# A change to a kernel

A Trainium2 kernel in raw Bass. Each change is traced through the code before it is run; then its result is given, and at the end why.

## The inputs

From the reference program:

~~~python
kernel_name = 'mk_adaln_ffn_d2_seqx_r8_9b0f8c'
~~~

The reference program's inputs, by name, type and shape:

~~~text
x: float32 [64, 32, 512]
cond_128: float32 [64, 128]
fside_S_0: float32 [32]
L0_cond_W0: float32 [128, 128]
L0_cond_b0: float32 [128]
L0_cond_W1: float32 [128, 128]
L0_cond_b1: float32 [128]
L0_cond_W2: float32 [128, 8]
L0_cond_b2: float32 [8]
L0_cond_weight: float32 [8, 32, 32, 1]
L0_cond_bias_k: float32 [8, 32]
L0_ffn_gate_w: int32 [512, 1792]
L0_ffn_gate_z: int32 [4, 1792]
L0_ffn_gate_s: float32 [4, 1792]
L0_ffn_up_w: int32 [512, 1792]
L0_ffn_up_z: int32 [4, 1792]
L0_ffn_up_s: float32 [4, 1792]
L0_ffn_down_w: int32 [1792, 512]
L0_ffn_down_z: int32 [14, 512]
L0_ffn_down_s: float32 [14, 512]
L1_cond_weight: float32 [32, 8, 9]
L1_cond_c_weight: float32 [32, 128]
L1_ffn_gate: float32 [8, 16]
L1_ffn_kernel: float32 [512, 512]
L1_ffn_bias: float32 [512]
L1_ffn_lora_A: float32 [16, 32, 512]
L1_ffn_lora_B: float32 [16, 512, 32]
L1_ffn_lora_A_shared: float32 [32, 512]
L1_ffn_lora_B_shared: float32 [512, 32]
~~~

## The kernel

This version passes the check below. Parts that the changes do not touch are left out, as marked.

~~~python
from contextlib import ExitStack
import concourse.bass as bass
from concourse import mybir
F32 = mybir.dt.float32
F32R = mybir.dt.float32r
I32 = mybir.dt.int32
ALU = mybir.AluOpType
ACT = mybir.ActivationFunctionType
AX = mybir.AxisListType
P = 128
B, S, H = 64, 32, 512
I = 1792
G = H // P
IT = I // P
TOK = 512
TB = B * S // TOK
BB = TOK // S
UNITS = TB * IT
PH = 4
C = H // P
KX = 8
NL, R = 16, 32
GB = 8
QB = 4
NQ = B // QB
BANKS = 8
LAG = 2
HBUF = LAG + 1
SLOTS = 4
AHEAD = 4
AGG_AT = (1, 3, 5)
MIX_AT = 8
WOVEN = {UNITS - 2: 2, UNITS - 1: 3, UNITS: 3}
LORA_A_AT, LORA_B_AT = (1, 2), (4, 6)
START = dict(w0=128, emb=B, b0=1, w1=128, b1=1, w2=KX, b2=KX, cw=128, fside=1)
CONV_W = 3 * P
KEEP = dict(ident=128, delta=32, wmix=2 * 32, gate=4 * GB, sgu=IT * 2 * G, sd=C * IT, bias=C, bk=32, sha=PH * R)
def spans(widths):
    at, out = 0, {}
    for name, w in widths.items():
        out[name] = (at, at + w)
        at += w
    return out, at
START_AT, START_W = spans(START)
KEEP_AT, KEEP_W = spans(KEEP)
def second_layer():
    out = []
    def add(engine, *tile):
        out.append((tile, engine))
# ... lines 50 to 67 left out
def ring_order():
    out = []
    def add(engine, *tile):
        out.append((tile, engine))
    def zero(it, kind):
        add("act" if kind == 2 else "dve", "zero", it, kind)
    start_codes = [(it, kind) for it in range(AHEAD) for kind in range(3)]
    def codes(n):
        for _ in range(min(n, len(start_codes))):
            zero(*start_codes.pop(0))
    add("act", "hid", 0)
    add("act", "hid", 1)
    add("act", "logit")
    add("dve", "ctx")
    codes(2)
    add("dve", "att")
    codes(3)
    add("act", "agg", 0)
    codes(4)
    for c in range(G):
        add("dve", "mix", 0, c)
        codes(1)
    codes(3 * AHEAD)
    second = second_layer()
    for u in range(UNITS + LAG):
        tb, it = divmod(u, IT)
        for g in range(G):
            prep = u + AHEAD < IT
            if u < UNITS:
                add("act" if g == 0 else "dve", "gate", u, g)
                if g == 2 and tb + 1 < TB and MIX_AT < it <= MIX_AT + G:
                    add("dve", "mix", tb + 1, it - MIX_AT - 1)
                if g == 1 and prep:
                    zero(u + AHEAD, 0)
                add("act" if g == 0 else "dve", "up", u, g)
                if g in (1, 2) and prep:
                    zero(u + AHEAD, g)
            if u >= LAG:
                add("act", "down", u - LAG, g)
            if g == 0 and u in AGG_AT:
                add("act", "agg", AGG_AT.index(u) + 1)
        out += [second.pop(0) for _ in range(WOVEN.get(u, 0))]
    return out + second
def ffn_block_kernel(nc, start, keep, conv, codes, zeros, x_rows, x_phase, k_raw, lora_a, lora_b, shared_b, out):
    ring = ring_order()
    place = {tile: n for n, (tile, _) in enumerate(ring)}
    turns = {"act": 0, "dve": 0}
# ... lines 115 to 118 left out
    with ExitStack() as ctx:
        def sb(name, shape, dt=F32):
            return ctx.enter_context(nc.sbuf_tensor(name, shape, dt))
        def sem(name):
            return ctx.enter_context(nc.semaphore(name))
        psum = ctx.enter_context(nc.psum_tensor("psum", [P, BANKS, 512], F32))
# ... lines 125 to 131 left out
        blocks = sb("blocks", [P, BB // 4, P])
        load = sb("load", [P, 5120])
        agg = sb("agg", [P, TB * 4, S])
        abr = sb("abr", [64, TOK], F32R)
        convw = sb("convw", [P, 2, 3 * P], F32R)
        kc = sb("kc", [P, KEEP_W])
        onesr = sb("onesr", [64, P], F32R)
        identr = sb("identr", [P, P], F32R)
        ones = sb("ones", [1, B])
        attrep = sb("attrep", [P, 2, B])
        att_t = sb("att_t", [KX, B])
        ctxb = sb("ctxb", [P, B])
        soft = sb("soft", [B, 4 + KX])
        silu_warm = sb("silu_warm", [1, 1])
        def kept(name, rows=P):
            a, b = KEEP_AT[name]
            return kc[0:rows, a:b]
# ... lines 149 to 151 left out
        sgu = kept("sgu").rearrange("p (t k g) -> p t k g", t=IT, k=2)
        sd = kept("sd").rearrange("p (c t) -> p c t", c=C)
        ident = kept("ident")
        acc_f = acc[:, :, :, :].rearrange("p a b t -> p (a b t)")
        def first(name, rows=P):
            a, b = START_AT[name]
            return acc_f[0:rows, a:b]
        att_wide = acc_f[0:B, 1024:1280]
        zeros_i = acc_f[0:3 * IT, 1280:1792].bitcast(I32)
        def abf(tb):
            return acc_f[0:KX, 1280:1792] if tb == 0 else load[0:KX, 4096:4608]
        hid_t = acc_f[:, 1792:1920].rearrange("p (n b) -> p n b", n=2)
        zeros_r = wgu_v[0:3 * IT, IT - 1, 1, :, :].rearrange("p g i -> p (g i)")
        stage = load[:, 0:2048].rearrange("p (s n) -> p s n", s=SLOTS)
        xrow = load[:, 2048:4096].rearrange("p (t h) -> p t h", t=4)
        chooser = load[:, 4096:5120].rearrange("p (k n) -> p k n", k=2)
        conv_f = agg[:, 4:16, :].rearrange("p n o -> p (n o)")
        k_f = load[:, 0:2048]
        la_f = load[:, 2048:4096].rearrange("p (k n) -> p k n", k=4)
        lb_f = la_f
        shb_f = acc_f[64:96, 0:512]
        cin = wgu[:, 0:2080].rearrange("p (s h b m) -> p s h b m", s=2, h=2, b=QB)
        kr = wgu[:, 2080:6176].rearrange("p (h k c m) -> p h k c m", h=2, k=PH, c=C)
        ar = wgu[:, 6176:9248].rearrange("p (h k t r) -> p h k t r", h=2, k=PH, t=TB)
        br = wgu[0:96, 9248:13344].rearrange("p (h t c m) -> p h t c m", h=2, t=TB, c=C)
# ... lines 177 to 185 left out
        codes_in = [sem(f"codes_in{s}") for s in range(SLOTS)]
        rows_in = sem("rows_in")
        resid_in = [sem(f"resid_in{t}") for t in range(TB)]
        k_in, la_in, lb_in, shb_in = sem("k_in"), sem("la_in"), sem("lb_in"), sem("shb_in")
        stored = [sem(f"stored{i}") for i in range(3)]
        filled = sem("filled")
        freed = {"act": sem("freed_act"), "dve": sem("freed_dve")}
# ... lines 193 to 195 left out
        warm = sem("warm")
        negmax_ready, exp_ready = sem("negmax_ready"), sem("exp_ready")
        dve_chain = sem("dve_chain")
        att_ready = sem("att_ready")
        chooser_ready = sem("chooser_ready")
        abf_ready = sem("abf_ready")
        ab_hi, ab_lo = sem("ab_hi"), sem("ab_lo")
        conv_hi, conv_lo = sem("conv_hi"), sem("conv_lo")
# ... lines 204 to 212 left out
        sh_hi, sh_lo = sem("sh_hi"), sem("sh_lo")
        gsel_ready = sem("gsel_ready")
        def bank(*tile):
            return psum[:, place[tile] % BANKS, :]
        def is_filled(eng, *tile):
            eng.wait_ge(filled, place[tile] + 1)
        def is_freed(eng, *tile):
            engine, count = freed_at[place[tile]]
            eng.wait_ge(freed[engine], count)
        def choose(eng, tb):
            if tb:
                is_filled(eng, "agg", tb - 1)
            for k in range(2):
                a = attrep[:, k, tb * BB:(tb + 1) * BB].unsqueeze(2).to_broadcast([P, BB, S])
                d = kept("delta").unsqueeze(1).to_broadcast([P, BB, S])
                last = eng.tensor_tensor(chooser[:, k, :].rearrange("p (b i) -> p b i", b=BB), a, d, ALU.mult)
            last.then_inc(chooser_ready, 1)
        def bias(eng, tb):
            if tb == 1:
                is_filled(eng, "agg", TB - 1)
            if tb > 1:
                eng.wait_ge(ab_lo, tb)
            a = att_t[:, tb * BB:(tb + 1) * BB].unsqueeze(2).to_broadcast([KX, BB, S])
            b = kept("bk", KX).unsqueeze(1).to_broadcast([KX, BB, S])
            eng.tensor_tensor(abf(tb).rearrange("k (b o) -> k b o", b=BB), a, b, ALU.mult)\
               .then_inc(abf_ready, 1)
        def bias_lo(eng, tb):
            eng.wait_ge(ab_hi, tb + 1)
            eng.tensor_tensor(abr[32:32 + KX, :], abf(tb), abr[0:KX, :], ALU.subtract)\
               .then_inc(ab_lo, 1)
# ... lines 243 to 246 left out
        def _(sp):
            def load_codes(it):
                for n in range(3 * it, 3 * it + 3):
                    if n >= SLOTS:
                        last_it, last_kind = divmod(n - SLOTS, 3)
                        if last_kind == 2:
                            sp.wait_ge(down_float, last_it + 1)
                        else:
                            is_freed(sp, "zero", last_it, last_kind)
                    sp.dma_start(stage[:, n % SLOTS, :].bitcast(I32), codes[n]).then_inc(codes_in[n % SLOTS], 16)
            def load_rows(tb):
                if tb:
                    sp.wait_ge(filled, place[("mix", tb - 1, G - 1)] + 1)
                sp.dma_start(xrow, x_rows[tb]).then_inc(rows_in, 16)
            sp.dma_start(acc_f[:, 0:START_W], start).then_inc(start_in, 16)
            sp.dma_start(kc[:, :], keep).then_inc(keep_in, 16)
            load_codes(0)
            load_rows(0)
            load_codes(1)
            sp.dma_start(conv_f, conv).then_inc(conv_in, 16)
            for it in range(2, IT):
                load_codes(it)
                if it == 4:
                    sp.dma_start(resid[:, 0:BB, :, :], x_phase[:, 0:BB]).then_inc(resid_in[0], 16)
                if it == 9:
                    load_rows(1)
            for tb in range(1, TB):
                sp.dma_start(resid[:, tb * BB:(tb + 1) * BB, :, :],
                             x_phase[:, tb * BB:(tb + 1) * BB]).then_inc(resid_in[tb], 16)
            for tb in range(2, TB):
                load_rows(tb)
            sp.wait_ge(filled, place[("mix", TB - 1, G - 1)] + 1)
            sp.dma_start(k_f, k_raw).then_inc(k_in, 16)
            sp.dma_start(la_f, lora_a).then_inc(la_in, 16)
            sp.wait_ge(hid_lo, UNITS)
            sp.dma_start(shb_f, shared_b).then_inc(shb_in, 16)
            is_filled(sp, "lora_a", PH - 1)
            sp.dma_start(lb_f, lora_b).then_inc(lb_in, 16)
            for n in range(TB * C):
                tb, c = divmod(n, C)
                is_freed(sp, "lin", tb, c)
                sp.dma_start(out[tb, c], staged[:, n % 3, :]).then_inc(stored[n % 3], 16)
            for s in range(3):
                sp.wait_ge(stored[s], 16 * len(range(s, TB * C, 3)))
        @block.tensor
        def _(pe):
            def claim(*tile):
                n = place[tile]
                if n >= BANKS:
                    engine, count = freed_at[n - BANKS]
                    pe.wait_ge(freed[engine], count)
                return psum[:, n % BANKS, :]
            def spread_zeros(it, kind):
                t = claim("zero", it, kind)
                if kind == 2:
                    pe.wait_ge(down_float, it + 1)
                    pe.matmul(t, identr[:, :], wd_v[:, it, :, :].rearrange("p a b -> p (a b)"),
                              start=True, stop=False)
                r = kind * IT + it
                pe.matmul(t, identr[0:3 * IT, r:r + 1].to_broadcast([3 * IT, P]), zeros_r,
                          start=(kind < 2), stop=True).then_inc(filled, 1)
            def aggregate(tb):
                t = claim("agg", tb)
                pe.wait_ge(chooser_ready, tb + 1)
                for n in range(4):
                    for k in range(2):
                        last = pe.matmul(t[:, n * S:(n + 1) * S], chooser[:, k, n * P:(n + 1) * P],
                                         kept("wmix").rearrange("p (k o) -> p k o", k=2)[:, k, :],
                                         start=(k == 0), stop=(k == 1))
                last.then_inc(filled, 1)
            def mix(tb, c):
                t = claim("mix", tb, c)
                if c == 0:
                    if tb == 0:
                        pe.wait_ge(memsets, 4)
                    pe.wait_ge(rows_in, 16 * (tb + 1))
                    pe.wait_ge(ab_lo, tb + 1)
                    pe.wait_ge(blocks_ready, tb + 1)
                pe.matmul(t, onesr[:, :], abr[:, :], start=True, stop=False)
                for n in range(4):
                    last = pe.matmul(t[:, n * P:(n + 1) * P], xrow[:, n, c * P:(c + 1) * P],
                                     blocks[:, n, :], start=False, stop=(n == 3))
                last.then_inc(filled, 1)
            def project(u, kind, g):
                tb, it = divmod(u, IT)
# ... lines 332 to 394 left out
            THREE = ((0, 0), (0, 1), (1, 0))
# ... lines 396 to 426 left out
            for (kind, *at), _ in ring:
                if kind == "hid" and at[0] == 0:
                    pe.wait_ge(start_in, 16)
                    pe.matmul(claim("hid", 0)[:, 0:B], first("w0"), first("emb"),
                              start=True, stop=True).then_inc(filled, 1)
                elif kind == "hid":
                    is_freed(pe, "hid", 0)
                    pe.matmul(claim("hid", 1)[:, 0:B], first("w1"), hid_t[:, 0, :],
                              start=True, stop=True).then_inc(filled, 1)
                elif kind == "logit":
                    t = claim("logit")[0:B, 0:KX]
                    is_freed(pe, "hid", 1)
                    pe.wait_ge(memsets, 1)
                    pe.matmul(t, hid_t[:, 1, :], first("w2"), start=True, stop=False)
                    pe.matmul(t, ones[:, :], first("b2", 1), start=False, stop=True).then_inc(filled, 1)
                elif kind == "ctx":
                    pe.matmul(claim("ctx")[:, 0:B], first("cw"), first("emb"),
                              start=True, stop=True).then_inc(filled, 1)
                elif kind == "att":
                    t = claim("att")
                    pe.wait_ge(att_ready, 1)
                    pe.wait_ge(keep_in, 16)
                    for k in range(2):
                        pe.transpose(t[:, k * B:(k + 1) * B], att_wide[:, k * P:(k + 1) * P], ident[0:B, 0:B])
                    pe.transpose(t[0:KX, 2 * B:3 * B], att_wide[:, 0:KX * R:R], ident[0:B, 0:B])\
                      .then_inc(filled, 1)
                elif kind == "zero":
                    if at == [0, 0]:
                        pe.wait_ge(zeros_ready, 1)
                    spread_zeros(*at)
                elif kind == "agg":
                    aggregate(*at)
                elif kind == "mix":
                    mix(*at)
                elif kind == "gate":
# ... lines 462 to 481 left out
        def _(act):
            act.dma_start(zeros_i, zeros).then_inc(zeros_in, 16)
            act.wait_ge(memsets, 1)
            act.activation(soft[0:1, 3:4], ones[0:1, 0:1], ACT.Gelu).then_inc(warm, 1)
            act.wait_ge(start_in, 16)
            def bias_hi(tb):
                act.wait_ge(abf_ready, tb + 1)
                act.wait_ge(memsets, 4)
                if tb:
                    act.wait_ge(filled, place[("mix", tb - 1, G - 1)] + 1)
                act.activation(abr[0:KX, :], abf(tb), ACT.Copy).then_inc(ab_hi, 1)
            def mixed_hi(tb, c):
                is_filled(act, "mix", tb, c)
                act.activation(mixed_v[:, tb % 2, 0, c, :], bank("mix", tb, c), ACT.Copy).then_inc(mix_hi, 1)
            def silu(u):
                is_freed(act, "gate", u, G - 1)
                g = acc[:, u % 2, 0, :]
                act.activation(g, g, ACT.Silu).then_inc(silu_done, 1)
            def first_group(u, kind):
                name = ("gate", "up")[kind]
                is_filled(act, name, u, 0)
                if u >= 2:
                    act.wait_ge(hid_lo, u - 1)
                act.activation(acc[:, u % 2, kind, :], bank(name, u, 0), ACT.Copy,
                               scale=sgu[:, u % IT, kind, 0:1]).then_inc(freed["act"], 1)
            def product_hi(u):
                act.wait_ge(prod_done, u + 1)
                act.activation(hid[:, u % HBUF, 0, :], acc[:, u % 2, 1, :], ACT.Copy).then_inc(hid_hi, 1)
            def scale_down(u, c):
                n = u * C + c
                is_filled(act, "down", u, c)
                if n >= 3:
                    act.wait_ge(added, n - 2)
                act.activation(part[:, n % 3, :], bank("down", u, c), ACT.Copy,
                               scale=sd[:, c, u % IT:u % IT + 1]).then_inc(freed["act"], 1)
            def down_to_float(it):
                n = 3 * it + 2
                act.wait_ge(codes_in[n % SLOTS], 16 * (n // SLOTS + 1))
                act.activation(wd_v[:, it, :, :].rearrange("p a b -> p (a b)"),
                               stage[:, n % SLOTS, :].bitcast(I32), ACT.Copy).then_inc(down_float, 1)
            def keep_down(it):
                is_filled(act, "zero", it, 2)
                act.activation(wd_v[:, it, :, :].rearrange("p a b -> p (a b)"), bank("zero", it, 2),
                               ACT.Copy).then_inc(freed["act"], 1)
            def keep_blocks(tb):
                is_filled(act, "agg", tb)
                if tb == 1:
                    act.wait_ge(conv_lo, 1)
                act.activation(agg[:, 4 * tb:4 * tb + 4, :],
                               bank("agg", tb)[:, 0:4 * S].rearrange("p (n o) -> p n o", n=4), ACT.Copy)\
                   .then_inc(freed["act"], 1)
            def place_blocks(tb):
                is_freed(act, "agg", tb)
                if tb:
                    act.wait_ge(filled, place[("mix", tb - 1, G - 1)] + 1)
                for j in range(4):
                    r = slice(S * j, S * j + S)
                    last = act.activation(blocks[r, :, r], agg[r, 4 * tb:4 * tb + 4, :], ACT.Copy)
                last.then_inc(blocks_ready, 1)
            def turned_hi(q):
                is_filled(act, "turn", q)
                if q == 0:
                    act.wait_ge(pads, 1)
                act.activation(cin[:, q % 2, 0, :, 1:1 + P],
                               bank("turn", q).rearrange("p (b m) -> p b m", b=QB), ACT.Copy)\
                   .then_inc(turn_hi, 1)
# ... lines 548 to 552 left out
            def second_layer_tile(kind, *at):
                if kind == "turn":
                    turned_hi(*at)
                    if at[0] == 3:
                        act.wait_ge(k_in, 16)
                        act.activation(kr[:, 0].rearrange("p k c m -> p (k c m)"), k_f, ACT.Copy)\
                           .then_inc(k_hi, 1)
                    if at[0] == 2:
                        for h in range(TB):
                            last = act.activation(ar[:, 0, :, h, 64:96],
                                                  kept("sha").rearrange("p (k r) -> p k r", k=PH), ACT.Copy)
                        last.then_inc(sh_hi, 1)
                    if at[0] == 4:
                        act.wait_ge(shb_in, 16)
                        for h in range(TB):
                            last = act.activation(br[64:96, 0, h, :, :].rearrange("p c m -> p (c m)"),
                                                  shb_f, ACT.Copy)
                        last.then_inc(sh_hi, 1)
                elif kind == "back":
                    back_in_hi(*at)
                elif kind == "lora_a":
                    is_filled(act, "lora_a", at[0])
                    act.activation(ar[:, 0, at[0], :, 0:64],
                                   bank("lora_a", at[0])[:, 0:GB * R].rearrange("p (t r) -> p t r", t=TB),
                                   ACT.Copy).then_inc(la_hi, 1)
                elif kind == "lora_b":
                    is_filled(act, "lora_b", at[0])
                    for h in range(2):
                        last = act.activation(
                            br[0:64, 0, 2 * at[0] + h, :, :].rearrange("p c m -> p (c m)"),
                            bank("lora_b", at[0])[64 * h:64 * h + 64, :], ACT.Copy)
                    last.then_inc(lb_hi, 1)
                elif kind == "ax":
                    tb = at[0]
                    is_filled(act, "ax", tb)
                    t = bank("ax", tb)
                    act.wait_ge(ax_pads, 2)
                    act.activation(axr[0:32, tb % 2, 0, 0:256], t[0:32, 0:256], ACT.Copy)
                    act.activation(axr[32:64, tb % 2, 0, 256:512], t[32:64, 256:512], ACT.Copy)
                    act.activation(axr[64:96, tb % 2, 0, :], t[64:96, :], ACT.Copy).then_inc(ax_hi, 1)
            for (kind, *at), _ in ring[:place["gate", 0, 0]]:
                if kind == "hid":
                    is_filled(act, "hid", at[0])
                    act.activation(hid_t[:, at[0], :], bank("hid", at[0])[:, 0:B], ACT.Gelu,
                                   bias=first(("b0", "b1")[at[0]])).then_inc(freed["act"], 1)
                elif kind == "logit":
                    act.wait_ge(warm, 1)
                    act.activation(soft[0:1, 3:4], ones[0:1, 0:1], ACT.Exp).then_inc(warm, 1)
                    act.wait_ge(negmax_ready, 1)
                    act.activation(soft[:, 4:4 + KX], bank("logit")[0:B, 0:KX], ACT.Exp, bias=soft[:, 1:2],
                                   accum_out=soft[:, 2:3]).then_inc(freed["act"], 1)
                    act.activation(silu_warm[:, :], ones[0:1, 0:1], ACT.Silu)
                elif kind == "zero" and at[1] == 1:
                    down_to_float(at[0])
                elif kind == "zero" and at[1] == 2:
                    keep_down(at[0])
                elif kind == "att":
                    bias_hi(0)
                elif kind == "agg":
                    keep_blocks(0)
                    place_blocks(0)
                elif kind == "mix":
                    mixed_hi(0, at[1])
            act.wait_ge(conv_in, 16)
            act.activation(convw[:, 0, :], conv_f, ACT.Copy).then_inc(conv_hi, 1)
            for u in range(UNITS + 1):
                tb, it = divmod(u, IT)
# ... lines 620 to 626 left out
                    scale_down(u - LAG, 0)
                if u + AHEAD < IT:
                    down_to_float(u + AHEAD)
                if u in AGG_AT:
                    keep_blocks(AGG_AT.index(u) + 1)
                if 1 <= u <= UNITS:
                    product_hi(u - 1)
                if tb + 1 < TB and MIX_AT < it <= MIX_AT + G:
# ... lines 635 to 649 left out
                second_layer_tile(*tile)
        @block.gpsimd
        def _(pool):
            pool.memset(ones[:, :], 1.0).then_inc(memsets, 1)
            pool.memset(onesr[:, :].bitcast(F32), 1.0).then_inc(memsets, 1)
            pool.memset(abr[:, :].bitcast(F32), 0.0).then_inc(memsets, 1)
            pool.memset(blocks[:, :, :], 0.0).then_inc(memsets, 1)
            is_freed(pool, "att")
            pool.wait_ge(keep_in, 16)
            for (kind, *at), _ in ring:
                if kind == "agg" and at[0] + 1 < TB:
                    choose(pool, at[0] + 1)
                elif kind == "gate" and at[1] == 0:
                    tb, it = divmod(at[0], IT)
                    if tb + 1 < TB and it == MIX_AT - 2:
                        pool.wait_ge(added, (at[0] - LAG) * C)
                        bias(pool, tb + 1)
                        pool.wait_ge(abf_ready, tb + 2)
                    if tb + 1 < TB and it == MIX_AT:
                        pool.wait_ge(added, (at[0] - LAG) * C)
                        bias_lo(pool, tb + 1)
                        pool.wait_ge(ab_lo, tb + 2)
                elif kind == "down":
                    u, c = at
                    tb = u // IT
                    if u % IT == 0 and c == 0:
                        pool.wait_ge(resid_in[tb], 16)
                    is_freed(pool, "down", u, c)
                    if u:
                        pool.wait_ge(added, (u - 1) * C + c + 1)
                    slot = (u * C + c) % 3
                    r = resid[:, tb * BB:(tb + 1) * BB, c, :]
                    pool.tensor_tensor(r, r, part[:, slot, :].rearrange("p (b o) -> p b o", b=BB),
                                       ALU.add).then_inc(added, 1)
            pool.wait_ge(added, UNITS * C)
            pool.memset(axr[0:32, :, :, 256:512].bitcast(F32), 0.0).then_inc(ax_pads, 1)
            pool.wait_ge(ax_pads, 1)
            pool.memset(axr[32:64, :, :, 0:256].bitcast(F32), 0.0).then_inc(ax_pads, 1)
            pool.wait_ge(ax_pads, 2)
            pool.wait_ge(sh_hi, 1)
            for h in range(TB):
                last = pool.tensor_tensor(ar[:, 1, :, h, 64:96], kept("sha").rearrange("p (k r) -> p k r", k=PH),
                                          ar[:, 0, :, h, 64:96], ALU.subtract)
            last.then_inc(sh_lo, 1)
            pool.wait_ge(k_hi, 1)
            pool.tensor_tensor(kr[:, 1].rearrange("p k c m -> p (k c m)"), k_f,
                               kr[:, 0].rearrange("p k c m -> p (k c m)"), ALU.subtract).then_inc(k_lo, 1)
            pool.wait_ge(sh_hi, 2)
            pool.wait_ge(k_lo, 1)
            for h in range(TB):
                last = pool.tensor_tensor(br[64:96, 1, h, :, :].rearrange("p c m -> p (c m)"), shb_f,
                                          br[64:96, 0, h, :, :].rearrange("p c m -> p (c m)"), ALU.subtract)
            last.then_inc(sh_lo, 1)
        @block.vector
        def _(dve):
            steps = [0]
            def chain(ins):
                steps[0] += 1
                ins.then_inc(dve_chain, 1)
                dve.wait_ge(dve_chain, steps[0])
# ... lines 710 to 718 left out
            def mixed_lo(tb, c):
                dve.wait_ge(mix_hi, tb * G + c + 1)
                dve.tensor_tensor(mixed_v[:, tb % 2, 1, c, :], bank("mix", tb, c),
                                  mixed_v[:, tb % 2, 0, c, :], ALU.subtract).then_inc(freed["dve"], 1)
# ... lines 723 to 810 left out
            for (kind, *at), _ in ring[:place["gate", 0, 0]]:
# ... lines 812 to 817 left out
                elif kind == "ctx":
                    is_filled(dve, "ctx")
                    dve.tensor_scalar(ctxb[:, :], bank("ctx")[:, 0:B], first("fside"), None, ALU.add)\
                       .then_inc(freed["dve"], 1)
                elif kind == "att":
                    is_freed(dve, "logit")
                    chain(dve.reciprocal(soft[:, 3:4], soft[:, 2:3]))
                    dve.tensor_scalar(att_wide.rearrange("b (k i) -> b k i", k=KX),
                                      soft[:, 4:4 + KX].unsqueeze(2).to_broadcast([B, KX, R]), soft[:, 3:4],
                                      None, ALU.mult).then_inc(att_ready, 1)
                    is_filled(dve, "att")
                    dve.tensor_copy(attrep[:, :, :].rearrange("p k b -> p (k b)"), bank("att")[:, 0:2 * B])
                    dve.tensor_copy(att_t[:, :], bank("att")[0:KX, 2 * B:3 * B]).then_inc(freed["dve"], 1)
                    is_freed(dve, "att")
                    choose(dve, 0)
                    bias(dve, 0)
                elif kind == "agg":
                    dve.wait_ge(memsets, 3)
                    bias_lo(dve, 0)
                elif kind == "mix":
                    mixed_lo(0, at[1])
            dve.wait_ge(conv_hi, 1)
            dve.tensor_tensor(convw[:, 1, :], conv_f, convw[:, 0, :], ALU.subtract).then_inc(conv_lo, 1)
            for u in range(UNITS + 1):
                tb, it = divmod(u, IT)
# ... lines 843 to 869 left out
def lay_out(d):
    import numpy as np
    def padded(a, rows=P):
        a = a.reshape(a.shape[0], -1)
        return np.concatenate([a, np.zeros((rows - a.shape[0], a.shape[1]), a.dtype)]) if a.shape[0] < rows else a
    def phase_cols(a):
        return a.reshape(*a.shape[:-1], P, C).swapaxes(-1, -2)
    x = d["x"]
    conv = np.zeros((3, PH, S, PH, S), np.float32)
# ... lines 879 to 887 left out
    start = dict(
        w0=d["L0_cond_W0"], w1=d["L0_cond_W1"], w2=d["L0_cond_W2"], emb=d["cond_128"].T,
        cw=np.tile(d["L1_cond_c_weight"].T, (1, PH)), b0=d["L0_cond_b0"][:, None], b1=d["L0_cond_b1"][:, None],
        fside=np.tile(d["fside_S_0"], PH)[:, None], b2=d["L0_cond_b2"][None, :])
    sgu = np.stack([d["L0_ffn_gate_s"], d["L0_ffn_up_s"]])
    keep = dict(
        ident=np.eye(P, dtype=np.float32), delta=np.tile(np.eye(S, dtype=np.float32), (P // S, 1)),
        wmix=d["L0_cond_weight"][..., 0].reshape(2, 4, S, S).transpose(1, 3, 0, 2),
        gate=np.repeat(d["L1_ffn_gate"].T.reshape(4, 4, 1, GB), R, axis=2).transpose(1, 2, 0, 3).reshape(P, 4 * GB),
        sgu=sgu.reshape(2, G, IT, P).transpose(3, 2, 0, 1),
        sd=phase_cols(d["L0_ffn_down_s"]).transpose(2, 1, 0),
        bias=d["L1_ffn_bias"].reshape(P, C), bk=d["L0_cond_bias_k"],
        sha=d["L1_ffn_lora_A_shared"].T.reshape(P, PH, R))
    keep["wmix"] = keep["wmix"].reshape(P, 2 * S)
    guw = np.stack([d["L0_ffn_gate_w"], d["L0_ffn_up_w"]]).reshape(2, G, P, IT, P).transpose(3, 2, 0, 1, 4)
    dw = phase_cols(d["L0_ffn_down_w"]).reshape(IT, P, 1, C, P)
    codes = np.concatenate([guw, dw], axis=2).reshape(IT, P, 3, 512).transpose(0, 2, 1, 3).reshape(3 * IT, P, 512)
    guz = np.stack([d["L0_ffn_gate_z"], d["L0_ffn_up_z"]]).reshape(2, G, IT, P).transpose(0, 2, 1, 3)
    zeros = np.concatenate([guz.reshape(2 * IT, 512), phase_cols(d["L0_ffn_down_z"]).reshape(IT, 512)])
    k = phase_cols(d["L1_ffn_kernel"]).reshape(P, PH * C * P)
    la = d["L1_ffn_lora_A"].reshape(4, 4 * R, P, PH).transpose(1, 0, 3, 2)
    lb = phase_cols(d["L1_ffn_lora_B"].transpose(0, 2, 1)).reshape(4, 4 * R, H).transpose(1, 0, 2)
    shb = phase_cols(d["L1_ffn_lora_B_shared"].T).reshape(R, H)
    arrays = dict(
        start=np.concatenate([padded(start[n]) for n in START], axis=1),
        keep=np.concatenate([padded(keep[n]) for n in KEEP], axis=1),
        conv=conv.reshape(3, P, P).transpose(1, 0, 2).reshape(P, CONV_W), codes=codes, zeros=zeros, x_rows=x.reshape(TB, 4, P, H).transpose(0, 2, 1, 3),
        x_phase=x.reshape(B, S, P, PH).transpose(2, 0, 3, 1), k_raw=k, lora_a=la.reshape(P, 4, H),
        lora_b=lb, shared_b=shb)
    return {n: np.ascontiguousarray(a) for n, a in arrays.items()}
def kernel(**inputs):
    import numpy as np
    from concourse import bacc
    from concourse.bass_utils import run_bass_kernel_spmd
    nc = bacc.Bacc("TRN2", target_bir_lowering=False, num_devices=1)
    arrays = lay_out({n: np.asarray(a) for n, a in inputs.items()})
    args = [nc.dram_tensor(n, a.shape, mybir.dt.from_np(a.dtype), kind="ExternalInput").ap()
            for n, a in arrays.items()]
    out = nc.dram_tensor("out", (TB, C, P, TOK), F32, kind="ExternalOutput").ap()
    ffn_block_kernel(nc, *args, out)
    r = run_bass_kernel_spmd(nc, [arrays], core_ids=[0])
    y = r.results[0]["out"].reshape(TB, C, P, BB, S)
    return np.ascontiguousarray(y.transpose(0, 3, 4, 2, 1)).reshape(B, S, H)
~~~

## The check

Each version is built for the chip and then run in the instruction-level simulator with its race detector on. The run must end, and the outputs must be finite and agree with the reference within bounds. A version can fail by a data race, a semaphore race, a deadlock, NaN or inf, wrong values, a read of memory that it has not written, or a refusal by the build. The simulator fills memory that was never written with NaN and refuses most reads of bytes that still belong to an earlier tile.

## Change 1, to the kernel above

~~~diff
--- before.py
+++ after.py
@@ -28,13 +28,13 @@
 HBUF = LAG + 1
 SLOTS = 4
 AHEAD = 4
-AGG_AT = (1, 3, 5)
+CODES_FIRST = 7
 MIX_AT = 8
 WOVEN = {UNITS - 2: 2, UNITS - 1: 3, UNITS: 3}
 LORA_A_AT, LORA_B_AT = (1, 2), (4, 6)
-START = dict(w0=128, emb=B, b0=1, w1=128, b1=1, w2=KX, b2=KX, cw=128, fside=1)
+START = dict(w0=128, emb=B, b0=1, w1=128, b1=1, w2=KX, b2=KX, cw=128, fside=1, sel=128, own=B // 4, one=B)
 CONV_W = 3 * P
-KEEP = dict(ident=128, delta=32, wmix=2 * 32, gate=4 * GB, sgu=IT * 2 * G, sd=C * IT, bias=C, bk=32, sha=PH * R)
+KEEP = dict(ident=128, delta=32, wmix=32 * KX, gate=4 * GB, sgu=IT * 2 * G, sd=C * IT, bias=C, bk=32)
 def spans(widths):
     at, out = 0, {}
     for name, w in widths.items():
@@ -81,9 +81,7 @@
     add("dve", "ctx")
     codes(2)
     add("dve", "att")
-    codes(3)
-    add("act", "agg", 0)
-    codes(4)
+    codes(CODES_FIRST)
     for c in range(G):
         add("dve", "mix", 0, c)
         codes(1)
@@ -104,11 +102,9 @@
                     zero(u + AHEAD, g)
             if u >= LAG:
                 add("act", "down", u - LAG, g)
-            if g == 0 and u in AGG_AT:
-                add("act", "agg", AGG_AT.index(u) + 1)
         out += [second.pop(0) for _ in range(WOVEN.get(u, 0))]
     return out + second
-def ffn_block_kernel(nc, start, keep, conv, codes, zeros, x_rows, x_phase, k_raw, lora_a, lora_b, shared_b, out):
+def ffn_block_kernel(nc, start, keep, conv, codes, zeros, x_rows, x_phase, k_raw, lora_a, lora_b, shared, out):
     ring = ring_order()
     place = {tile: n for n, (tile, _) in enumerate(ring)}
     turns = {"act": 0, "dve": 0}
@@ -137,8 +133,7 @@
         kc = sb("kc", [P, KEEP_W])
         onesr = sb("onesr", [64, P], F32R)
         identr = sb("identr", [P, P], F32R)
-        ones = sb("ones", [1, B])
-        attrep = sb("attrep", [P, 2, B])
+        att_rows = sb("att_rows", [P, B // 4, KX])
         att_t = sb("att_t", [KX, B])
         ctxb = sb("ctxb", [P, B])
         soft = sb("soft", [B, 4 + KX])
@@ -156,20 +151,23 @@
         def first(name, rows=P):
             a, b = START_AT[name]
             return acc_f[0:rows, a:b]
-        att_wide = acc_f[0:B, 1024:1280]
-        zeros_i = acc_f[0:3 * IT, 1280:1792].bitcast(I32)
+        conv_f = acc_f[:, 704:704 + CONV_W]
+        att_own = acc_f[0:B, 1088:1088 + (B // 4) * KX].rearrange("b (n k) -> b n k", k=KX)
+        att_n = acc_f[0:B, 1216:1216 + KX]
+        zeros_i = acc_f[0:3 * IT, 1536:2048].bitcast(I32)
         def abf(tb):
-            return acc_f[0:KX, 1280:1792] if tb == 0 else load[0:KX, 4096:4608]
-        hid_t = acc_f[:, 1792:1920].rearrange("p (n b) -> p n b", n=2)
+            return acc_f[0:KX, 1536:2048] if tb == 0 else load[0:KX, 4096:4608]
+        hid_t = acc_f[:, 1280:1408].rearrange("p (n b) -> p n b", n=2)
         zeros_r = wgu_v[0:3 * IT, IT - 1, 1, :, :].rearrange("p g i -> p (g i)")
         stage = load[:, 0:2048].rearrange("p (s n) -> p s n", s=SLOTS)
         xrow = load[:, 2048:4096].rearrange("p (t h) -> p t h", t=4)
-        chooser = load[:, 4096:5120].rearrange("p (k n) -> p k n", k=2)
-        conv_f = agg[:, 4:16, :].rearrange("p n o -> p (n o)")
+        terms = load[:, 4096:5120].rearrange("p (n o k) -> p n o k", n=4, k=KX)
         k_f = load[:, 0:2048]
         la_f = load[:, 2048:4096].rearrange("p (k n) -> p k n", k=4)
         lb_f = la_f
+        shared_f = acc_f[:, 0:640]
         shb_f = acc_f[64:96, 0:512]
+        sha_f = acc_f[:, 512:640].rearrange("p (k r) -> p k r", k=PH)
         cin = wgu[:, 0:2080].rearrange("p (s h b m) -> p s h b m", s=2, h=2, b=QB)
         kr = wgu[:, 2080:6176].rearrange("p (h k c m) -> p h k c m", h=2, k=PH, c=C)
         ar = wgu[:, 6176:9248].rearrange("p (h k t r) -> p h k t r", h=2, k=PH, t=TB)
@@ -186,7 +184,7 @@
         codes_in = [sem(f"codes_in{s}") for s in range(SLOTS)]
         rows_in = sem("rows_in")
         resid_in = [sem(f"resid_in{t}") for t in range(TB)]
-        k_in, la_in, lb_in, shb_in = sem("k_in"), sem("la_in"), sem("lb_in"), sem("shb_in")
+        k_in, la_in, lb_in, shared_in = sem("k_in"), sem("la_in"), sem("lb_in"), sem("shared_in")
         stored = [sem(f"stored{i}") for i in range(3)]
         filled = sem("filled")
         freed = {"act": sem("freed_act"), "dve": sem("freed_dve")}
@@ -197,7 +195,8 @@
         negmax_ready, exp_ready = sem("negmax_ready"), sem("exp_ready")
         dve_chain = sem("dve_chain")
         att_ready = sem("att_ready")
-        chooser_ready = sem("chooser_ready")
+        agg_ready = sem("agg_ready")
+        pool_chain = sem("pool_chain")
         abf_ready = sem("abf_ready")
         ab_hi, ab_lo = sem("ab_hi"), sem("ab_lo")
         conv_hi, conv_lo = sem("conv_hi"), sem("conv_lo")
@@ -219,17 +218,13 @@
         def is_freed(eng, *tile):
             engine, count = freed_at[place[tile]]
             eng.wait_ge(freed[engine], count)
-        def choose(eng, tb):
-            if tb:
-                is_filled(eng, "agg", tb - 1)
-            for k in range(2):
-                a = attrep[:, k, tb * BB:(tb + 1) * BB].unsqueeze(2).to_broadcast([P, BB, S])
-                d = kept("delta").unsqueeze(1).to_broadcast([P, BB, S])
-                last = eng.tensor_tensor(chooser[:, k, :].rearrange("p (b i) -> p b i", b=BB), a, d, ALU.mult)
-            last.then_inc(chooser_ready, 1)
+        def mixing_terms(eng, tb):
+            a = att_rows[:, 4 * tb:4 * tb + 4, :].unsqueeze(2).to_broadcast([P, 4, S, KX])
+            w = kept("wmix").rearrange("p (o k) -> p o k", k=KX).unsqueeze(1).to_broadcast([P, 4, S, KX])
+            return eng.tensor_tensor(terms, a, w, ALU.mult)
         def bias(eng, tb):
             if tb == 1:
-                is_filled(eng, "agg", TB - 1)
+                eng.wait_ge(agg_ready, TB)
             if tb > 1:
                 eng.wait_ge(ab_lo, tb)
             a = att_t[:, tb * BB:(tb + 1) * BB].unsqueeze(2).to_broadcast([KX, BB, S])
@@ -279,7 +274,7 @@
             sp.dma_start(k_f, k_raw).then_inc(k_in, 16)
             sp.dma_start(la_f, lora_a).then_inc(la_in, 16)
             sp.wait_ge(hid_lo, UNITS)
-            sp.dma_start(shb_f, shared_b).then_inc(shb_in, 16)
+            sp.dma_start(shared_f, shared).then_inc(shared_in, 16)
             is_filled(sp, "lora_a", PH - 1)
             sp.dma_start(lb_f, lora_b).then_inc(lb_in, 16)
             for n in range(TB * C):
@@ -305,20 +300,11 @@
                 r = kind * IT + it
                 pe.matmul(t, identr[0:3 * IT, r:r + 1].to_broadcast([3 * IT, P]), zeros_r,
                           start=(kind < 2), stop=True).then_inc(filled, 1)
-            def aggregate(tb):
-                t = claim("agg", tb)
-                pe.wait_ge(chooser_ready, tb + 1)
-                for n in range(4):
-                    for k in range(2):
-                        last = pe.matmul(t[:, n * S:(n + 1) * S], chooser[:, k, n * P:(n + 1) * P],
-                                         kept("wmix").rearrange("p (k o) -> p k o", k=2)[:, k, :],
-                                         start=(k == 0), stop=(k == 1))
-                last.then_inc(filled, 1)
             def mix(tb, c):
                 t = claim("mix", tb, c)
                 if c == 0:
                     if tb == 0:
-                        pe.wait_ge(memsets, 4)
+                        pe.wait_ge(memsets, 3)
                     pe.wait_ge(rows_in, 16 * (tb + 1))
                     pe.wait_ge(ab_lo, tb + 1)
                     pe.wait_ge(blocks_ready, tb + 1)
@@ -436,9 +422,8 @@
                 elif kind == "logit":
                     t = claim("logit")[0:B, 0:KX]
                     is_freed(pe, "hid", 1)
-                    pe.wait_ge(memsets, 1)
                     pe.matmul(t, hid_t[:, 1, :], first("w2"), start=True, stop=False)
-                    pe.matmul(t, ones[:, :], first("b2", 1), start=False, stop=True).then_inc(filled, 1)
+                    pe.matmul(t, first("one", 1), first("b2", 1), start=False, stop=True).then_inc(filled, 1)
                 elif kind == "ctx":
                     pe.matmul(claim("ctx")[:, 0:B], first("cw"), first("emb"),
                               start=True, stop=True).then_inc(filled, 1)
@@ -446,16 +431,12 @@
                     t = claim("att")
                     pe.wait_ge(att_ready, 1)
                     pe.wait_ge(keep_in, 16)
-                    for k in range(2):
-                        pe.transpose(t[:, k * B:(k + 1) * B], att_wide[:, k * P:(k + 1) * P], ident[0:B, 0:B])
-                    pe.transpose(t[0:KX, 2 * B:3 * B], att_wide[:, 0:KX * R:R], ident[0:B, 0:B])\
-                      .then_inc(filled, 1)
+                    pe.matmul(t[:, 0:P], first("sel", B), att_own.rearrange("b n k -> b (n k)"), start=True, stop=True)
+                    pe.transpose(t[0:KX, P:P + B], att_n, ident[0:B, 0:B]).then_inc(filled, 1)
                 elif kind == "zero":
                     if at == [0, 0]:
                         pe.wait_ge(zeros_ready, 1)
                     spread_zeros(*at)
-                elif kind == "agg":
-                    aggregate(*at)
                 elif kind == "mix":
                     mix(*at)
                 elif kind == "gate":
@@ -482,11 +463,11 @@
         def _(act):
             act.dma_start(zeros_i, zeros).then_inc(zeros_in, 16)
             act.wait_ge(memsets, 1)
-            act.activation(soft[0:1, 3:4], ones[0:1, 0:1], ACT.Gelu).then_inc(warm, 1)
+            act.activation(soft[0:1, 3:4], blocks[0:1, 0, 0:1], ACT.Gelu).then_inc(warm, 1)
             act.wait_ge(start_in, 16)
             def bias_hi(tb):
                 act.wait_ge(abf_ready, tb + 1)
-                act.wait_ge(memsets, 4)
+                act.wait_ge(memsets, 3)
                 if tb:
                     act.wait_ge(filled, place[("mix", tb - 1, G - 1)] + 1)
                 act.activation(abr[0:KX, :], abf(tb), ACT.Copy).then_inc(ab_hi, 1)
@@ -523,15 +504,8 @@
                 is_filled(act, "zero", it, 2)
                 act.activation(wd_v[:, it, :, :].rearrange("p a b -> p (a b)"), bank("zero", it, 2),
                                ACT.Copy).then_inc(freed["act"], 1)
-            def keep_blocks(tb):
-                is_filled(act, "agg", tb)
-                if tb == 1:
-                    act.wait_ge(conv_lo, 1)
-                act.activation(agg[:, 4 * tb:4 * tb + 4, :],
-                               bank("agg", tb)[:, 0:4 * S].rearrange("p (n o) -> p n o", n=4), ACT.Copy)\
-                   .then_inc(freed["act"], 1)
             def place_blocks(tb):
-                is_freed(act, "agg", tb)
+                act.wait_ge(agg_ready, tb + 1)
                 if tb:
                     act.wait_ge(filled, place[("mix", tb - 1, G - 1)] + 1)
                 for j in range(4):
@@ -554,16 +528,14 @@
                 if kind == "turn":
                     turned_hi(*at)
                     if at[0] == 3:
+                        act.wait_ge(shared_in, 16)
+                        for h in range(TB):
+                            last = act.activation(ar[:, 0, :, h, 64:96], sha_f, ACT.Copy)
+                        last.then_inc(sh_hi, 1)
                         act.wait_ge(k_in, 16)
                         act.activation(kr[:, 0].rearrange("p k c m -> p (k c m)"), k_f, ACT.Copy)\
                            .then_inc(k_hi, 1)
-                    if at[0] == 2:
-                        for h in range(TB):
-                            last = act.activation(ar[:, 0, :, h, 64:96],
-                                                  kept("sha").rearrange("p (k r) -> p k r", k=PH), ACT.Copy)
-                        last.then_inc(sh_hi, 1)
                     if at[0] == 4:
-                        act.wait_ge(shb_in, 16)
                         for h in range(TB):
                             last = act.activation(br[64:96, 0, h, :, :].rearrange("p c m -> p (c m)"),
                                                   shb_f, ACT.Copy)
@@ -597,19 +569,17 @@
                                    bias=first(("b0", "b1")[at[0]])).then_inc(freed["act"], 1)
                 elif kind == "logit":
                     act.wait_ge(warm, 1)
-                    act.activation(soft[0:1, 3:4], ones[0:1, 0:1], ACT.Exp).then_inc(warm, 1)
+                    act.activation(soft[0:1, 3:4], blocks[0:1, 0, 0:1], ACT.Exp).then_inc(warm, 1)
                     act.wait_ge(negmax_ready, 1)
                     act.activation(soft[:, 4:4 + KX], bank("logit")[0:B, 0:KX], ACT.Exp, bias=soft[:, 1:2],
                                    accum_out=soft[:, 2:3]).then_inc(freed["act"], 1)
-                    act.activation(silu_warm[:, :], ones[0:1, 0:1], ACT.Silu)
+                    act.activation(silu_warm[:, :], blocks[0:1, 0, 0:1], ACT.Silu)
                 elif kind == "zero" and at[1] == 1:
                     down_to_float(at[0])
                 elif kind == "zero" and at[1] == 2:
                     keep_down(at[0])
                 elif kind == "att":
                     bias_hi(0)
-                elif kind == "agg":
-                    keep_blocks(0)
                     place_blocks(0)
                 elif kind == "mix":
                     mixed_hi(0, at[1])
@@ -627,8 +597,6 @@
                     scale_down(u - LAG, 0)
                 if u + AHEAD < IT:
                     down_to_float(u + AHEAD)
-                if u in AGG_AT:
-                    keep_blocks(AGG_AT.index(u) + 1)
                 if 1 <= u <= UNITS:
                     product_hi(u - 1)
                 if tb + 1 < TB and MIX_AT < it <= MIX_AT + G:
@@ -650,16 +618,29 @@
                 second_layer_tile(*tile)
         @block.gpsimd
         def _(pool):
-            pool.memset(ones[:, :], 1.0).then_inc(memsets, 1)
+            pool.memset(blocks[:, :, :], 0.0).then_inc(memsets, 1)
             pool.memset(onesr[:, :].bitcast(F32), 1.0).then_inc(memsets, 1)
             pool.memset(abr[:, :].bitcast(F32), 0.0).then_inc(memsets, 1)
-            pool.memset(blocks[:, :, :], 0.0).then_inc(memsets, 1)
             is_freed(pool, "att")
             pool.wait_ge(keep_in, 16)
+            pool_steps = 0
+            pool.wait_ge(memsets, 3)
+            bias(pool, 0)
+            bias_lo(pool, 0)
+            pool.wait_ge(agg_ready, 1)
+            pool.wait_ge(ab_lo, 1)
+            for tb in range(1, TB):
+                ins = mixing_terms(pool, tb)
+                for half in (4, 2, 1):
+                    pool_steps += 1
+                    ins.then_inc(pool_chain, 1)
+                    pool.wait_ge(pool_chain, pool_steps)
+                    to = terms[:, :, :, 0:half] if half > 1 else agg[:, 4 * tb:4 * tb + 4, :].unsqueeze(3)
+                    ins = pool.tensor_tensor(to, terms[:, :, :, 0:half], terms[:, :, :, half:2 * half], ALU.add)
+                ins.then_inc(agg_ready, 1)
+                pool.wait_ge(agg_ready, tb + 1)
             for (kind, *at), _ in ring:
-                if kind == "agg" and at[0] + 1 < TB:
-                    choose(pool, at[0] + 1)
-                elif kind == "gate" and at[1] == 0:
+                if kind == "gate" and at[1] == 0:
                     tb, it = divmod(at[0], IT)
                     if tb + 1 < TB and it == MIX_AT - 2:
                         pool.wait_ge(added, (at[0] - LAG) * C)
@@ -688,7 +669,7 @@
             pool.wait_ge(ax_pads, 2)
             pool.wait_ge(sh_hi, 1)
             for h in range(TB):
-                last = pool.tensor_tensor(ar[:, 1, :, h, 64:96], kept("sha").rearrange("p (k r) -> p k r", k=PH),
+                last = pool.tensor_tensor(ar[:, 1, :, h, 64:96], sha_f,
                                           ar[:, 0, :, h, 64:96], ALU.subtract)
             last.then_inc(sh_lo, 1)
             pool.wait_ge(k_hi, 1)
@@ -822,18 +803,18 @@
                 elif kind == "att":
                     is_freed(dve, "logit")
                     chain(dve.reciprocal(soft[:, 3:4], soft[:, 2:3]))
-                    dve.tensor_scalar(att_wide.rearrange("b (k i) -> b k i", k=KX),
-                                      soft[:, 4:4 + KX].unsqueeze(2).to_broadcast([B, KX, R]), soft[:, 3:4],
-                                      None, ALU.mult).then_inc(att_ready, 1)
+                    dve.scalar_tensor_tensor(
+                        att_own, soft[:, 4:4 + KX].unsqueeze(1).to_broadcast([B, B // 4, KX]), soft[:, 3:4],
+                        first("own", B).unsqueeze(2).to_broadcast([B, B // 4, KX]), ALU.mult, ALU.mult)
+                    dve.tensor_scalar(att_n, soft[:, 4:4 + KX], soft[:, 3:4], None, ALU.mult)\
+                       .then_inc(att_ready, 1)
                     is_filled(dve, "att")
-                    dve.tensor_copy(attrep[:, :, :].rearrange("p k b -> p (k b)"), bank("att")[:, 0:2 * B])
-                    dve.tensor_copy(att_t[:, :], bank("att")[0:KX, 2 * B:3 * B]).then_inc(freed["dve"], 1)
+                    dve.tensor_copy(att_t[:, :], bank("att")[0:KX, P:P + B])
+                    dve.tensor_copy(att_rows[:, :, :].rearrange("p n k -> p (n k)"), bank("att")[:, 0:P])\
+                       .then_inc(freed["dve"], 1)
                     is_freed(dve, "att")
-                    choose(dve, 0)
-                    bias(dve, 0)
-                elif kind == "agg":
-                    dve.wait_ge(memsets, 3)
-                    bias_lo(dve, 0)
+                    chain(mixing_terms(dve, 0))
+                    dve.tensor_reduce(agg[:, 0:4, :], terms, AX.X, ALU.add).then_inc(agg_ready, 1)
                 elif kind == "mix":
                     mixed_lo(0, at[1])
             dve.wait_ge(conv_hi, 1)
@@ -888,17 +869,17 @@
     start = dict(
         w0=d["L0_cond_W0"], w1=d["L0_cond_W1"], w2=d["L0_cond_W2"], emb=d["cond_128"].T,
         cw=np.tile(d["L1_cond_c_weight"].T, (1, PH)), b0=d["L0_cond_b0"][:, None], b1=d["L0_cond_b1"][:, None],
-        fside=np.tile(d["fside_S_0"], PH)[:, None], b2=d["L0_cond_b2"][None, :])
+        fside=np.tile(d["fside_S_0"], PH)[:, None], b2=d["L0_cond_b2"][None, :], one=np.ones((1, B)),
+        sel=np.arange(B)[:, None] % 4 == np.arange(P) // S, own=np.arange(B)[:, None] // 4 == np.arange(B // 4))
+    start = {n: a.astype(np.float32) for n, a in start.items()}
     sgu = np.stack([d["L0_ffn_gate_s"], d["L0_ffn_up_s"]])
     keep = dict(
         ident=np.eye(P, dtype=np.float32), delta=np.tile(np.eye(S, dtype=np.float32), (P // S, 1)),
-        wmix=d["L0_cond_weight"][..., 0].reshape(2, 4, S, S).transpose(1, 3, 0, 2),
+        wmix=np.tile(d["L0_cond_weight"][..., 0].transpose(2, 1, 0), (P // S, 1, 1)),
         gate=np.repeat(d["L1_ffn_gate"].T.reshape(4, 4, 1, GB), R, axis=2).transpose(1, 2, 0, 3).reshape(P, 4 * GB),
         sgu=sgu.reshape(2, G, IT, P).transpose(3, 2, 0, 1),
         sd=phase_cols(d["L0_ffn_down_s"]).transpose(2, 1, 0),
-        bias=d["L1_ffn_bias"].reshape(P, C), bk=d["L0_cond_bias_k"],
-        sha=d["L1_ffn_lora_A_shared"].T.reshape(P, PH, R))
-    keep["wmix"] = keep["wmix"].reshape(P, 2 * S)
+        bias=d["L1_ffn_bias"].reshape(P, C), bk=d["L0_cond_bias_k"])
     guw = np.stack([d["L0_ffn_gate_w"], d["L0_ffn_up_w"]]).reshape(2, G, P, IT, P).transpose(3, 2, 0, 1, 4)
     dw = phase_cols(d["L0_ffn_down_w"]).reshape(IT, P, 1, C, P)
     codes = np.concatenate([guw, dw], axis=2).reshape(IT, P, 3, 512).transpose(0, 2, 1, 3).reshape(3 * IT, P, 512)
@@ -907,13 +888,15 @@
     k = phase_cols(d["L1_ffn_kernel"]).reshape(P, PH * C * P)
     la = d["L1_ffn_lora_A"].reshape(4, 4 * R, P, PH).transpose(1, 0, 3, 2)
     lb = phase_cols(d["L1_ffn_lora_B"].transpose(0, 2, 1)).reshape(4, 4 * R, H).transpose(1, 0, 2)
-    shb = phase_cols(d["L1_ffn_lora_B_shared"].T).reshape(R, H)
+    shared = np.zeros((P, H + PH * R), np.float32)
+    shared[64:96, 0:H] = phase_cols(d["L1_ffn_lora_B_shared"].T).reshape(R, H)
+    shared[:, H:] = d["L1_ffn_lora_A_shared"].T.reshape(P, PH * R)
     arrays = dict(
         start=np.concatenate([padded(start[n]) for n in START], axis=1),
         keep=np.concatenate([padded(keep[n]) for n in KEEP], axis=1),
         conv=conv.reshape(3, P, P).transpose(1, 0, 2).reshape(P, CONV_W), codes=codes, zeros=zeros, x_rows=x.reshape(TB, 4, P, H).transpose(0, 2, 1, 3),
         x_phase=x.reshape(B, S, P, PH).transpose(2, 0, 3, 1), k_raw=k, lora_a=la.reshape(P, 4, H),
-        lora_b=lb, shared_b=shb)
+        lora_b=lb, shared=shared)
     return {n: np.ascontiguousarray(a) for n, a in arrays.items()}
 def kernel(**inputs):
     import numpy as np
~~~

### Trace

1. Hunks in order.
- Constants: `AGG_AT` goes, `CODES_FIRST = 7` comes. START gains sel, own and one; KEEP's wmix grows to 256 and sha goes.
- Ring: all "agg" tiles go.
- Buffers: `ones` and `attrep` go, `att_rows` comes. `conv_f` moves from `agg` to `acc_f[:, 704:1088]`. `att_own`, `att_n`, `hid_t`, `zeros_i` and `abf(0)` move within `acc_f`. `terms` replaces `chooser`; `shared_f` holds shb and sha.
- Semaphores: `agg_ready` and `pool_chain` come, `chooser_ready` goes, `shb_in` becomes `shared_in`.
- PE: `aggregate` goes; att is a matmul with sel plus one transpose.
- ACT: warm-ups read `blocks`; `keep_blocks` goes with its `conv_lo` wait; `place_blocks` waits `agg_ready`; the sha copy moves from turn 2 to turn 3.
- Pool: three memsets, bias for tb 0, and the mixing sums for tb 1..3.
- DVE: att computation, and the mixing sum for tb 0.
- Host: matching arrays.

2. START width: 128+64+1+128+1+8+8+128+1 = 467, plus 128+16+64 = 675. In `acc_f` (2048 columns, given `[:, u % 2, kind, :]` of 512): start 0..675, conv 704..1088, att_own 1088..1216, att_n 1216..1224, hid_t 1280..1408, zeros_i and abf(0) 1536..2048. All are disjoint except the last pair.

3. Can Pool's `bias(pool, 0)` overwrite `zeros_i` while it is still being converted? The ring puts zero(0,0) before att, and PE does `pe.wait_ge(zeros_ready, 1)` there. Pool starts after `is_freed(pool, "att")`, which follows att's fill. Provided `zeros_ready` marks the end of the conversion (left out), the chain is ordered.

4. SBUF growth: kc gains 192-128 = 64 columns; `ones` gives back 64; attrep 128 columns against att_rows 16*8 = 128. Net zero.

5. att values. sel is b%4 == p//32 and own is b//4 == n, so PSUM row p, entry (n,k) is att[4n + p//32, k]. `mixing_terms` takes rows 4tb..4tb+3 of n, hence b = 16tb + 4n + j, matching `place_blocks` row groups j. wmix: the old form put k and i on partitions and o last, so the weight is [k,o,i]; the new `transpose(2, 1, 0)` gives i,o,k, read as "(o k)". Values agree. The K=64 matmul and the transpose write columns 0..128 and 128..192 of one bank, and neither accumulates, so the bits do not matter.

6. DVE: `scalar_tensor_tensor` has operands at partition 0 in SBUF; the reciprocal is chained first. `own` arrived with `start_in`, which precedes logit's fill. `chain(mixing_terms(dve, 0))` precedes the reduce over k into `agg[:, 0:4, :]`. Legal fp32.

7. Pool sums, tb=1: mix increments pool_chain to 1, waited; add of half 4 makes it 2, waited; add of half 2 makes it 3, waited; half 1 writes `agg[:, 4:8, :]` and increments agg_ready to 2, waited before tb=2 reuses `terms`. The last trip ends at agg_ready 4, pool_chain 9. DVE's first use of `terms` is closed by `pool.wait_ge(agg_ready, 1)`. DVE's increment precedes Pool's, so no mixed counting. `bias(1)` in load 4096..4608 waits `agg_ready` TB.

8. memsets: blocks now comes first, and ACT's warm-up reads it after `memsets >= 1`. ones has no readers left in the printed code: logit uses `first("one", 1)`. `bias_lo` and `bias_hi` wait 3, PE's mix waits 3.

9. Could ACT stall at "att"? `bias_hi(0)` waits for Pool, which waits for att freed by DVE; `place_blocks(0)` waits for DVE's reduce. Neither needs a later ACT instruction. No cycle there.

10. Shared load: it waits `hid_lo, UNITS`; the columns 512..640 now added belong to `acc[:,0,1,:]`, last used by u=54, whose product is done then. ACT waits `shared_in` at turn 3 now rather than turn 4. If turn 3 came ahead of `product_hi(55)` in ACT's program, that would be a cycle; second_layer and ACT's dispatch lines are left out, so its place is not shown and is left open. Pool reads sha_f after `sh_hi >= 1`.

11. The removed `keep_blocks(1)` carried `act.wait_ge(conv_lo, 1)`, which guarded `conv_f` when it lay in `agg`. Its new home is 704..1088 of `acc_f`. Which writers reach it? `first_group(u, kind)` writes `acc[:, u % 2, kind, :]`: (0, gate) 0..512, (0, up) 512..1024, (1, gate) 1024..1536. So up(0,0) overwrites conv columns 704..1024.

12. Readers of `conv_f`: ACT's own `convw[:, 0, :]` copy, in program order ahead of the loop, and DVE's `dve.tensor_tensor(convw[:, 1, :], conv_f, convw[:, 0, :], ALU.subtract).then_inc(conv_lo, 1)`, which waits `conv_hi`. Is that read ordered before ACT's up(0,0) write? ACT waits only `is_filled(act, name, u, 0)`; the `hid_lo` wait applies from u=2.

13. Does PE's up(0,0) depend on DVE work after conv_lo? Places: hid 0,1, logit 2, ctx 3, zeros 4,5, att 6, zeros 7..13, mix 14, 16, 18, 20 with zeros 15, 17, 19; gate(0,0) 21, up(0,0) 22. Claim of 22 needs tile 14, mix(0,0), freed by `mixed_lo` before conv_lo. The projection needs at most mix(0,3)'s lo part, also before conv_lo in DVE's program. Weights of unit 0 are among the earlier zeros. So no printed edge passes through conv_lo.

14. Could the left-out ACT lines put `silu(0)` (which waits for gate(0,3), freed by DVE after conv_lo) ahead of the up copy? Places continue gate(0,1) 23, zero 24, up 25, zero 26, gate(0,2) 27, up 28, zero 29, gate(0,3) 30. Tile 30 claims the bank of tile 22, up(0,0), freed by that very ACT copy. Silu first would deadlock the passing version too, so the up copy comes first. The left-out lines are unchanged, and before this change they had no `conv_f` in `acc` to protect.

15. The (1, gate) write over 1024..1088 is later: gate(1,0) at place 32 claims tile 24, a DVE-freed zero or later DVE work, so that one is ordered behind conv_lo. Only 704..1024 is exposed.

16. Timing usually favours DVE: its subtraction of 384 columns starts once conv_hi lands, while PE still runs gate(0,0) and up(0,0). That is likelihood, not order; the engines are independent and synchronise only through semaphores, as the Trainium skill's architecture page says.

17. Weighing: values, space and new semaphores hold on the printed lines. Turn 3's position is an unseen risk. The certain gap is DVE's conv_lo read of `conv_f` against ACT's copy of up(0,0) into the same bytes with no wait left between them. A race detector working on ordering should report it early in unit 0, so a data race is the forecast.

Verdict before the run: it fails with a data race (chance of passing: 17 in 100).

### Result

The version failed with a data race.

~~~text
RaceCondition: Single-core race (core 0)
WRITE(blocks) without proper synchronization with prior op READ(blocks) which is Activation instruction #7, but this WRITE is only synchronized with Activation instructions through #6.
Prior Instruction I-3291 : ACT Activation out=[dt.float32@silu_warm_set:[[1, 1], [1, 1]]] in=[dt.float32@blocks_set:[[512, 1], [1, 1]], 0, 1, 0] func=ActivationFunctionType.Silu 
Current Instruction I-3298 : ACT Activation wait:S[agg_ready]>=1 out=[dt.float32@blocks_set:[[512, 32], [128, 4], [1, 32]]] in=[dt.float32@agg_set:[[512, 32], [1, 128]], 0, 1, 0] func=ActivationFunctionType.Copy 
~~~

## Trying a fix

The message names ACT's Silu warm-up, Activation instruction #7, as the reader of `blocks`; the writer is the first copy of `place_blocks(0)`, which waits `agg_ready >= 1`. The change moved the warm-up inputs from `ones` to `blocks`. The Silu has no increment. The `agg_ready` chain passes through the softmax Exp, #6, DVE and PE's att, so it proves ACT only through #6; `bias_hi(0)` waits on nothing after #7 either. The earlier Gelu and Exp warm-ups are covered. A repair must signal the Silu's completion and wait for it before the write. `warm` already counts the other two warm-ups, so 3 names all of them. The same slip, a buffer moved without its guard, stands in steps 11 to 13: `conv_f` is read by DVE up to `conv_lo`, and ACT's up(0,0) copy overwrites columns 704..1024 without waiting.

~~~diff
--- before.py
+++ after.py
@@ -484,4 +484,6 @@
                 if u >= 2:
                     act.wait_ge(hid_lo, u - 1)
+                if u == 0 and kind == 1:
+                    act.wait_ge(conv_lo, 1)
                 act.activation(acc[:, u % 2, kind, :], bank(name, u, 0), ACT.Copy,
                                scale=sgu[:, u % IT, kind, 0:1]).then_inc(freed["act"], 1)
@@ -506,4 +508,5 @@
                                ACT.Copy).then_inc(freed["act"], 1)
             def place_blocks(tb):
+                act.wait_ge(warm, 3)
                 act.wait_ge(agg_ready, tb + 1)
                 if tb:
@@ -574,5 +577,5 @@
                     act.activation(soft[:, 4:4 + KX], bank("logit")[0:B, 0:KX], ACT.Exp, bias=soft[:, 1:2],
                                    accum_out=soft[:, 2:3]).then_inc(freed["act"], 1)
-                    act.activation(silu_warm[:, :], blocks[0:1, 0, 0:1], ACT.Silu)
+                    act.activation(silu_warm[:, :], blocks[0:1, 0, 0:1], ACT.Silu).then_inc(warm, 1)
                 elif kind == "zero" and at[1] == 1:
                     down_to_float(at[0])
~~~

`warm` reaches exactly 3 from ACT's own three warm-ups, all issued before `place_blocks(0)`, so the write follows the Silu's read. The `conv_lo` wait needs DVE's subtraction, which needs only `conv_hi` and work ahead of unit 0, so it adds no cycle and orders both `conv_f` reads before up(0,0). No space changes. The main remaining risk is the unseen place of turn 3, whose `shared_in` wait could deadlock if it precedes `product_hi(55)`. Chance of passing: 77 in 100.

The patched version passed the check.

The run confirms the patched version in the simulator; it was not run on a chip. It also shows that turn 3's `shared_in` wait does not deadlock. The patch removes the reported fault with a real wait and keeps the change. `warm, 3` is redundant for later tb. The try's "must" is too strict: reading one column of `first("one", 1)` in the Silu, or waiting for a later ACT instruction's increment such as `down_float`, was another repair (neither was run). "the softmax Exp, #6" is an inference, since the message names only #7. The `conv_lo` hunk was not tested alone.

## Why change 1 failed

The rule, from the message, is that program order between two activations on ACT does not count as synchronization. In the first kernel the warm-ups read `ones`, which no ACT instruction writes, so nothing had to follow the Silu.

A chip would likely not be harmed: the Trainium skill calls ScalarE's queue strict FIFO, and no printed line reads `silu_warm`. For the Silu, then, the `warm` wait mainly satisfies the check. The `conv_f` gap is different: DVE's read and ACT's write are on two engines, so a chip has no program order between them.

The trace in hindsight. Right outcome, wrong cause: step 13 settled on `conv_f`, while the message names `blocks`. Step 8 tested the warm-ups only as reads after the memset; the Silu's read against ACT's later write of `blocks` was never tested. Step 17 is false in "new semaphores hold": `agg_ready` does not reach the Silu. Its "should report it early in unit 0" was not tested: the run stopped at `place_blocks(0)`, before the unit loop. Step 12 is false in letting ACT's own `convw[:, 0, :]` read of `conv_f` pass on program order: by the message's rule that read too was unordered against ACT's up(0,0) write (not run), and the `conv_lo` wait covers it through `conv_hi`. Recounted and correct: START 675, places 21, 22 and 30, `pool_chain` 9. Steps 3, 10, 13 and 14 rested partly on left-out lines.

To carry over. When a change redirects a read, even a throwaway one, to a buffer that the same engine later writes, check that the write follows an explicit drain or waits, directly or through other engines, on a semaphore incremented by that read or by a later compute instruction of that engine, since this checker did not take ACT's program order as ordering here.
